# A change to a kernel

A Trainium2 kernel in raw Bass. Each change is traced through the code before it is run; then its result is given, and at the end why.

## The inputs

The reference program's inputs, by name, type and shape:

~~~text
x: float32 [50000, 128]
src: int32 [25000]
dst: int32 [25000]
edge_attr_128: float32 [25000, 128]
edge_type_8: int32 [25000]
edge_weight: float32 [25000]
L0_gnn_w1a: float32 [128, 64]
L0_gnn_b1a: float32 [64]
L0_gnn_w1b: float32 [64, 64]
L0_gnn_b1b: float32 [64]
L0_gnn_w2a: float32 [64, 256]
L0_gnn_b2a: float32 [256]
L0_gnn_w2b: float32 [256, 256]
L0_gnn_b2b: float32 [256]
L0_gnn_wl: float32 [256, 128]
L0_gnn_bl: float32 [128]
L1_gnn_bases: float32 [4, 128, 128]
L1_gnn_w_comp: float32 [8, 4]
L2_gnn_W: float32 [128, 128]
L2_gnn_bias: float32 [128]
L3_gnn_W: float32 [3, 128, 128]
L3_gnn_att_src: float32 [3, 128]
L3_gnn_att_dst: float32 [3, 128]
L3_gnn_W_e: float32 [3, 128, 128]
L3_gnn_att_edge: float32 [3, 128]
L3_gnn_bias: float32 [3, 128]
L3_gnn_ln_gamma: float32 [3, 128]
L3_gnn_ln_beta: float32 [3, 128]
~~~

## The kernel

This version passes the check below. Parts that the changes do not touch are left out, as marked.

~~~python
from contextlib import ExitStack
import numpy as np
import concourse.bass as bass
from concourse import mybir
F32 = mybir.dt.float32
I32 = mybir.dt.int32
BF16 = mybir.dt.bfloat16
ALU = mybir.AluOpType
ACT = mybir.ActivationFunctionType
AXX = mybir.AxisListType.X
N = 50000
E = 25000
D = 128
H = 64
CE = 127
G4 = 4
ROWP = 100
CHUNKS = 2 * ROWP
USED = -(-E // CE)
AG = CHUNKS // G4
SLOTS = 128 * CHUNKS
GN = 128 * G4
DG = -(-N // GN)
NPAD = DG * GN
XW = D + 4
# ... lines 26 to 35 left out
NR = 3
XR = 6
L = 3
NODES = L * DG
# ... lines 40 to 52 left out
def gat_plan():
    plan, at, n = [], 0.0, 0
    for layer in range(L):
# ... lines 56 to 58 left out
        begun, first, a, open_to, end = at, len(plan), 0, 0, AG + (5 if last else 4)
# ... lines 60 to 95 left out
def wait(eng, sem, value):
    if not isinstance(value, int) or value > 0:
        eng.wait_ge(sem, value)
class Chain:
    def __init__(self, eng, sem, per):
        self.eng, self.sem, self.per, self.j = eng, sem, per, per
# ... lines 102 to 116 left out
class Net:
# ... lines 118 to 120 left out
    def scope(self, phase):
        ctx = ExitStack()
        nc = self.nc
        def sb(name, shape, dt=F32):
            return ctx.enter_context(nc.sbuf_tensor(f"{phase}_{name}", shape, dt))
        def ps(name, shape=(128, 512)):
            return ctx.enter_context(nc.psum_tensor(f"{phase}_{name}", list(shape), F32))
        sems = []
        def sem(name):
            sems.append(nc.alloc_semaphore(name=f"{phase}_{name}"))
            return sems[-1]
# ... lines 132 to 135 left out
        return ctx, sb, ps, sem
    def part(self, name):
        mem = ExitStack()
        nc = self.nc
        def sb(n, shape, dt=F32):
            return mem.enter_context(nc.sbuf_tensor(f"{name}_{n}", shape, dt))
        def ps(n, shape=(128, 512)):
            return mem.enter_context(nc.psum_tensor(f"{name}_{n}", list(shape), F32))
        return mem, sb, ps
    def allocate(self, ctx):
        nc = self.nc
        self.begun = ctx.enter_context(nc.semaphore("begun"))
        self.got = ctx.enter_context(nc.semaphore("got"))
        self.x_copied = ctx.enter_context(nc.semaphore("x_copied"))
        def sb(name, shape, dt=F32):
            return ctx.enter_context(nc.sbuf_tensor(name, shape, dt))
        def dram(name, rows, width, dt=F32):
            return nc.dram_tensor(name, (rows, width), dt, kind="Internal").ap()
        self.ident = sb("ident", [128, 128])
# ... lines 155 to 161 left out
        self.end = sb("end", [ROWP, 256])
# ... lines 163 to 172 left out
        self.eps = sb("eps", [128, 1])
# ... lines 174 to 185 left out
    def allocate_early(self, ctx):
        nc = self.nc
        def sb(name, shape, dt=F32):
            return ctx.enter_context(nc.sbuf_tensor(name, shape, dt))
# ... lines 190 to 212 left out
    def hold(self, eng, *waits):
        waits = [(sem, v if isinstance(v, int) else eng.to_reg(v)) for sem, v in waits]
        eng.wait_ge(self.begun, 1)
        for sem, value in waits:
# ... lines 217 to 223 left out
    def weights_parts(self, sb, ps, sem):
# ... lines 225 to 231 left out
        p_t = ps("p_t"); p_w = ps("p_w"); p_c = ps("p_c"); p_x = ps("p_x"); mean2 = sb("mean2", [128, 6]); even = sem("even")
# ... lines 233 to 268 left out
        def fill(pool):
            nc.gpsimd.memset(self.ident[:], 0.0).then_inc(ready, 1)
            nc.gpsimd.memset(ones[:], 1.0).then_inc(ready, 1)
            nc.gpsimd.memset(self.eps[:], EPS).then_inc(ready, 1)
            nc.gpsimd.memset(spread[:, 3, :], 0.0).then_inc(zeroed, 1)
            nc.gpsimd.memset(begin[:], 0.0).then_inc(self.begun, 1)
# ... lines 275 to 280 left out
        def fold(dve):
# ... lines 282 to 310 left out
            nc.vector.tensor_scalar(self.wgam[:], self.ident[:], -1.0 / D, gcol[:, 2:3], ALU.add, ALU.mult).then_inc(kept, 1)
            dve.wait_ge(made, 1)
            nc.vector.tensor_copy(self.wc[:].rearrange("p a b -> p (a b)"), p_w[:, 0:2 * D]).then_inc(kept, 1)
            nc.vector.tensor_tensor(self.bc[:], p_w[:, 2 * D:3 * D], self.bc[:], ALU.add).then_inc(kept, 1)
# ... lines 315 to 335 left out
        def turn(pe):
# ... lines 337 to 342 left out
            nc.tensor.transpose(p_x[:, 3 * D:4 * D], wgr[:], self.ident[:]).then_inc(turned, 1)
# ... lines 344 to 360 left out
    def segments_parts(self, sb, ps, sem):
# ... lines 362 to 377 left out
        halves = lambda x: x.rearrange("p (j k) -> p j k", j=2)
# ... lines 379 to 412 left out
        def tell(pool):
# ... lines 414 to 420 left out
            nc.gpsimd.memset(self.end[:], 0.0).then_inc(told, 1)
            nc.gpsimd.memset(start[:], 0.0).then_inc(told, 1)
            nc.gpsimd.memset(self.startneg[:], 0.0).then_inc(told, 1)
        def find(dve):
            count = [0]
            def after(ins):
                count[0] += 1
                ins.then_inc(v, 1)
                dve.wait_ge(v, count[0])
# ... lines 430 to 435 left out
            nc.vector.tensor_scalar(halves(row[:, 1])[:, :, 1:128], cur, float(N - 1), None, ALU.min).then_inc(dst_row, 1)
# ... lines 437 to 442 left out
            nc.vector.tensor_tensor(at(start), cur, halves(dstf[:, 0:RE]), ALU.not_equal).then_inc(v, 1)
            nc.vector.tensor_tensor(at(self.end), cur, halves(dstf[:, 2:RE + 2]), ALU.not_equal).then_inc(v, 1)
            nc.vector.tensor_copy(halves(row[:, 0])[:, :, 1:128], halves(raw[:, 0])).then_inc(v, 1)
            nc.vector.tensor_copy(halves(row[:, 3])[:, :, 1:128], halves(wr[:])).then_inc(v, 1)
            nc.vector.tensor_copy(halves(row[:, 4])[:, :, 1:128], halves(raw[:, 1])).then_inc(v, 1)
            count[0] += 5
            dve.wait_ge(v, count[0])
            nc.vector.tensor_scalar(self.notend[:], self.end[:], -1.0, 1.0, ALU.mult, ALU.add).then_inc(v, 1)
            nc.vector.tensor_scalar(self.startneg[:], start[:], -BIG, None, ALU.mult).then_inc(v, 1)
            nc.vector.tensor_scalar(halves(row[:, 2])[:, :, 1:128], cur, float(-FAR), None, ALU.add).then_inc(v, 1)
            nc.vector.tensor_tensor(tmp[:], self.end[:], pos[:], ALU.mult).then_inc(v, 1)
# ... lines 454 to 507 left out
    def phase_start(self):
        nc = self.nc
        ctx, sb, ps, sem = self.scope("st")
        with ctx:
            w_load, w_store, w_fill, w_fold, w_turn, ready = self.weights_parts(sb, ps, sem)
            g_load, g_store, g_fill, g_find, g_turn = self.segments_parts(sb, ps, sem)
# ... lines 514 to 558 left out
    def slot_gathers(self, pool, ring, sem, arrived, turned, taken):
        nc, a = self.nc, self.a
        mapped = sem("g_mapped")
        begun = self.dense_begun
        done = [0]
        def after_ticks(ops):
            wait(pool, begun, min(done[0] // PACE + 1, DG))
# ... lines 566 to 612 left out
    def norm_apply(self, out, rows, rs, nb, tiles=range(G4)):
        for j in tiles:
            last = self.nc.scalar.activation(out[:, j, :], rows[:, j, :], ACT.Identity,
                                             bias=nb[:, j:j + 1], scale=rs[:, j:j + 1])
# ... lines 617 to 619 left out
    def dense_part(self, block, sem, pool_program):
        nc, a = self.nc, self.a
        mem, sb, ps = self.part("de")
        with mem:
# ... lines 624 to 676 left out
            def _(pe):
                def step(k, u):
# ... lines 679 to 721 left out
                    if live(k, u, 7, DG):
                        pe.wait_ge(s["act_x3t"], i - 6)
                        wait(pe, s["act_h0"], i - 7)
                        self.gat_rows(x3t, p_h, 0).then_inc(s["pe_h0"], 1)
                steps(pe, DG, 7, step, 3)
            @block.scalar
            def _(act):
                def step(k, u):
# ... lines 730 to 738 left out
                    if live(k, u, 1, DG):
# ... lines 740 to 742 left out
                        nc.scalar.activation(ht[:], p_b[:, 0:256], ACT.Relu, bias=self.b1b2[:]).then_inc(s["act_b"], 1)
# ... lines 744 to 756 left out
                    if live(k, u, 6, DG):
                        w = (u - 6) % UN
                        act.wait_ge(s["dve_ss2"], i - 5)
                        nc.scalar.activation(sd2[:, w], ss2[:, w], ACT.Sqrt, bias=self.eps[:], scale=1.0 / D).then_inc(s["act_sd2"], 1)
                    if live(k, u, 0, DG):
                        act.wait_ge(s["pe_a"], i + 1)
                        wait(act, s["pe_b"], i)
                        nc.scalar.activation(ha[:], p_a[:, 0:256], ACT.Relu, bias=self.b1a2[:]).then_inc(s["act_a"], 1)
# ... lines 765 to 769 left out
                    if live(k, u, 3, DG):
                        w = (u - 3) % UN
                        act.wait_ge(s["dve_inv"], i - 2)
                        nc.scalar.activation(rs[:, w], inv[:, w], ACT.Sqrt).then_inc(s["act_rs"], 1)
                    if live(k, u, 5, DG):
# ... lines 775 to 778 left out
                        nc.scalar.activation(x3[:, w % 2], v[:, w % 2], ACT.Square).then_inc(s["act_sq"], 1)
# ... lines 780 to 872 left out
        for w, sem in enumerate(sems):
# ... lines 874 to 879 left out
    def gin1_part(self, block, sem, xs, arrived, turned, taken):
        nc, a = self.nc, self.a
        mem, sb, ps = self.part("g1")
        with mem:
# ... lines 884 to 962 left out
            def _(act):
                def step(k, u):
                    i = UN * k + u
                    if live(k, u, 3, AG):
                        act.wait_ge(s["pe_a"], i - 2)
                        wait(act, s["pe_b"], i - 3)
                        nc.scalar.activation(ha[:], p_a[0:H, :], ACT.Relu, bias=self.b1a[:]).then_inc(s["act_a"], 1)
                    if live(k, u, 4, AG):
                        act.wait_ge(s["pe_b"], i - 3)
                        act.wait_ge(s["dve_b"], i - 3)
                        nc.scalar.activation(self.hidden(i - 4), p_b[0:H, :], ACT.Relu, bias=self.b1b[:]).then_inc(s["act_b"], 1)
# ... lines 974 to 977 left out
                def after(ins):
                    count[0] += 1
                    ins.then_inc(s["mix"], 1)
                    dve.wait_ge(s["mix"], count[0])
# ... lines 982 to 1037 left out
    def phase_dense_gin1(self):
        nc = self.nc
        ctx, sb, ps, sem = self.scope("dg")
# ... lines 1041 to 1047 left out
    def phase_gin2(self):
        nc = self.nc
        ctx, sb, ps, sem = self.scope("g2")
        with ctx:
# ... lines 1052 to 1157 left out
            def _(act):
                def step(k, u):
                    i = UN * k + u
                    def rectify(t):
                        if live(k, u, 3, AG):
                            act.wait_ge(s["pe_c"], 2 * (i - 3) + t + 1)
                            wait(act, s["pe_o"], i - 4)
                            nc.scalar.activation(hh[:, (u - 3) % 2, t, :], (p_c0, p_c1)[t][:], ACT.Relu,
                                                 bias=self.b2a[:, t:t + 1]).then_inc(s["act_c"], 1)
# ... lines 1167 to 1175 left out
                    if live(k, u, 6, AG):
                        w = (u - 6) % UN
                        act.wait_ge(s["dve_inv"], i - 5)
                        nc.scalar.activation(rs[:, w], inv[:, w], ACT.Sqrt).then_inc(s["act_rs"], 1)
# ... lines 1180 to 1183 left out
                    if i == term_steps[3] + 3:
                        act.wait_ge(fin, 2)
                        nc.scalar.activation(self.dis[:], tmp[:, 1, :], ACT.Sqrt).then_inc(root, 1)
# ... lines 1187 to 1191 left out
                def after(ins):
                    count[0] += 1
                    ins.then_inc(mix, 1)
                    dve.wait_ge(mix, count[0])
# ... lines 1196 to 1289 left out
    def phase_rgcn(self):
        nc = self.nc
        ctx, sb, ps, sem = self.scope("rg")
        with ctx:
# ... lines 1294 to 1365 left out
            def _(act):
                def step(k, u):
# ... lines 1368 to 1406 left out
                    if live(k, u, 6, AG):
# ... lines 1408 to 1410 left out
                        nc.scalar.activation(sd[:, w], ss[:, w], ACT.Sqrt, bias=self.eps[:], scale=1.0 / D).then_inc(s["act_sd"], 1)
# ... lines 1412 to 1420 left out
                    if live(k, u, 5, AG):
# ... lines 1422 to 1424 left out
                        nc.scalar.activation(sq[:, w % 2], r[:, w], ACT.Square).then_inc(s["act_sq"], 1)
# ... lines 1426 to 1429 left out
            def _(dve):
                parts = Chain(dve, sem("parts"), 4)
                def step(k, u):
# ... lines 1433 to 1464 left out
                    if live(k, u, 6, AG):
                        w = (u - 6) % UN
                        dve.wait_ge(s["act_sd"], i - 5)
# ... lines 1468 to 1480 left out
                    if live(k, u, 5, AG):
                        w = (u - 5) % UN
                        dve.wait_ge(s["act_sq"], i - 4)
                        wait(dve, s["act_sd"], i - 5 - UN + 1)
                        nc.vector.tensor_reduce(ss[:, w], sq[:, w % 2], AXX, ALU.add).then_inc(s["dve_ss"], 1)
                written_out(AG, 8, step)
    def gat_rows(self, xt, p_h, layer, tiles=range(G4)):
        for j in tiles:
            last = self.nc.tensor.matmul(p_h[:, j // 2, (j % 2) * XW:(j % 2 + 1) * XW], xt[:, j * D:(j + 1) * D],
                                         self.wx[:, layer, :], start=True, stop=True)
        return last
    def mean_squares(self, p_q, sq):
        for j in range(G4):
            last = self.nc.tensor.matmul(p_q[:, j:j + 1], sq[:, j * D:(j + 1) * D], self.mean_col[:], start=True, stop=True)
        return last
    def over(self, col, width):
        return col.rearrange("p (c o) -> p c o", o=1).to_broadcast([128, col.shape[1], width])
    def gat_rows_out(self, rows, p_h, inv=None, half=(0, 1)):
        for b in half:
            t = p_h[:, b, 0:2 * XW].rearrange("p (b f) -> p b f", b=2)
            if inv is None:
                last = self.nc.vector.tensor_copy(rows[:, 2 * b:2 * b + 2, :], t)
            else:
                last = self.nc.vector.tensor_tensor(rows[:, 2 * b:2 * b + 2, :], t, self.over(inv[:, 2 * b:2 * b + 2], XW), ALU.mult)
        return last
# ... lines 1506 to 1510 left out
    def phase_gcn(self):
        nc = self.nc
        ctx, sb, ps, sem = self.scope("gc")
        with ctx:
# ... lines 1515 to 1523 left out
            names = ("pe_t", "dve_s", "pe_g", "dve_b", "dve_v", "act_sq", "dve_ss", "act_sd", "dve_rs", "act_x3",
# ... lines 1525 to 1555 left out
            def _(pe):
                def step(k, u):
                    i = UN * k + u
                    if live(k, u, 1, AG):
                        f, w = (u - 1) % UN, (u - 1) % 2
                        self.hold(pe, (garr[f], self.ring_rows(k + (0 if u < 1 else 1), i - 1)), (s["dve_s"], i - 2))
                        for j in range(G4):
                            t = nc.tensor.transpose(p_t[:, w, j * D:(j + 1) * D], ring[:, f, j, :], self.ident[:])
                        t.then_inc(s["pe_t"], 1)
                    if live(k, u, 7, AG):
                        self.hold(pe, (s["act_x3"], i - 6), (s["act_x"], i - 7))
                        for j in range(G4):
                            t = nc.tensor.transpose(p_x[:, j * D:(j + 1) * D], x3[:, (u - 7) % UN, j, :], self.ident[:])
# ... lines 1569 to 1576 left out
                    if live(k, u, 7, AG):
                        pe.wait_ge(s["act_x"], i - 6)
                        wait(pe, s["act_h"], i - 7)
                        self.gat_rows(x3t, p_h, 0).then_inc(s["pe_h"], 1)
                written_out(AG, 7, step)
            @block.scalar
            def _(act):
                def step(k, u):
                    i = UN * k + u
                    if live(k, u, 5, AG):
# ... lines 1587 to 1589 left out
                        nc.scalar.activation(sd[:, w], ss[:, w], ACT.Sqrt, bias=self.eps[:], scale=1.0 / D).then_inc(s["act_sd"], 1)
# ... lines 1591 to 1611 left out
                    if live(k, u, 4, AG):
# ... lines 1613 to 1615 left out
                        nc.scalar.activation(sq[:, u % 2], v[:, w], ACT.Square).then_inc(s["act_sq"], 1)
                written_out(AG, 8, step)
            @block.vector
            def _(dve):
                def step(k, u):
# ... lines 1621 to 1646 left out
                    if live(k, u, 5, AG):
                        w = (u - 5) % UN
                        dve.wait_ge(s["act_sd"], i - 4)
                        wait(dve, s["act_x3"], i - 5 - UN + 1)
                        nc.vector.reciprocal(rs[:, w], sd[:, w]).then_inc(s["dve_rs"], 1)
                    if live(k, u, 4, AG):
                        w = u % UN
                        dve.wait_ge(s["act_sq"], i - 3)
                        wait(dve, s["act_sd"], i - 4 - UN + 1)
                        nc.vector.tensor_reduce(ss[:, w], sq[:, u % 2], AXX, ALU.add).then_inc(s["dve_ss"], 1)
                written_out(AG, 5, step)
    def phase_gats(self):
        nc = self.nc
        plan = gat_plan()
        ctx, sb, ps, sem = self.scope("t")
        with ctx:
            nh = sb("nh", [128, NR, G4, XW]); nnt = sb("nnt", [D, 2, GN]); nsq = sb("nsq", [D, 2, GN])
            nsd = sb("nsd", [128, 2, G4]); ninv = sb("ninv", [128, 2, G4])
            ah = sb("ah", [128, NR, G4, XW]); fl = sb("fl", [128, UN, GN], BF16)
            tt = sb("tt", [D, 2, GN]); ant = sb("ant", [D, 2, GN]); asq = sb("asq", [D, 2, GN])
            asd = sb("asd", [128, 2, G4]); ainv = sb("ainv", [128, 2, G4])
            own = sb("own", [128, CHUNKS]); fill = sb("fill", [ROWP, 256]); base = sb("base", [ROWP, 256])
            ownend = sb("ownend", [ROWP, 256]); lo = sb("lo", [ROWP, 256]); tm = sb("tm", [ROWP, 256])
            fwd = sb("fwd", [ROWP, 256]); bwd = sb("bwd", [ROWP, 256]); mx = sb("mx", [ROWP, 256]); ex = sb("ex", [ROWP, 2, 256])
            edge = sb("edge", [1, 2, ROWP + 1]); in2 = sb("in2", [ROWP, 2]); one = sb("one", [1, 128])
            run0 = edge[:, 1]; runf = sb("runf", [1, ROWP + 1]); runb = sb("runb", [1, ROWP + 1])
# ... lines 1673 to 1679 stand in the diff
            got = [sem(f"got{b}") for b in range(len(BATCHES))]
            hn = sb("hn", [128, 2, 3, G4, XW])
            nhn, ahn = hn[:, 0], hn[:, 1]
            held = hn[:].rearrange("p a b j f -> p (a b) (j f)")[:, :, 0:GN].rearrange("p r (j f) -> p r j f", f=D)
# ... lines 1684 to 1690 left out
            xa_bet, xa_y, xa_sq, xa_ss, xa_sd, xa_inv, xa_act, xa_dve = (
                sem(n) for n in ("xa_bet", "xa_y", "xa_sq", "xa_ss", "xa_sd", "xa_inv", "xa_act", "xa_dve"))
            pe_nt, act_nt, act_nq, pe_nq, pe_nh, dve_ninv, dve_nhn = (
                sem(n) for n in ("pe_nt", "act_nt", "act_nq", "pe_nq", "pe_nh", "dve_ninv", "dve_nhn"))
# ... lines 1695 to 1700 stand in the diff
            idp = self.ident[0:ROWP, 0:ROWP]
            halves = lambda x: x.rearrange("q (p j) -> q j p", j=2)
            msg = lambda c: self.msgs[:, c, 0:D]
            NB = len(BATCHES) - 1
            SLOT2 = (L - 1) * AG
            roots = {}
            for n, a, w in plan:
                if n is not None and 0 <= n - 2 < NODES:
                    roots["n", n - 2] = len(roots) + 1
                if a is not None and 0 <= a[1] - 3 < AG:
                    roots["a", a[0] * AG + a[1] - 3] = len(roots) + 1
            batch_of = lambda g: [b for b, (r0, r1) in enumerate(BATCHES) if 2 * r0 <= g * G4 < 2 * r1][0]
            chunks_of = lambda b: min(USED, 2 * BATCHES[b][1]) - 2 * BATCHES[b][0]
            node_item = lambda i: i - FIRST2 if FIRST2 <= i < NODES else None
            n_item = lambda k: 0 <= k < DG
            a_item = lambda k: 0 <= k < AG
            block = ctx.enter_context(nc.Block())
            first_tick = [min(t for t, (n, a, w) in enumerate(plan) if w is not None and w[0] == layer) - 2 for layer in range(L)]
            piece_tick = {}
            for t, (n, a, w) in enumerate(plan):
                if w is not None and w[1] is not None:
                    piece_tick.setdefault((w[0], w[1]), t)
            def after_items(layer, b, count):
                seen, t, what, value = 0, first_tick[layer], "nodes", 0
                while seen < count and t < piece_tick[layer, b] - 2:
                    n, a, w = plan[t]
                    if n is not None and n < NODES:
                        seen, what, value = seen + 1, "nodes", n + 1
                    if a is not None and a[1] <= AG:
                        seen = seen + 1
                        if n is None and a[1] > 0:
# ... lines 1732 to 1763 left out
            def _(sp):
                def nodes(i):
                    if i < NODES:
                        layer, g = divmod(i, DG)
                        wait(sp, pe_nt, i - NR + 1)
                        if layer > 0:
                            sp.wait_ge(nout[(i - DG) % 3], 16 * ((i - DG) // 3 + 1))
                        sp.dma_start(nh[:, i % NR], self.nodes(self.th[layer], 0, g)).then_inc(narr[i % NR], 16)
                    if FIRST2 <= i - 1 < NODES:
# ... lines 1773 to 1775 left out
                    if 0 <= i - 4 < FIRST2:
                        layer, g = divmod(i - 4, DG)
                        sp.wait_ge(dve_nhn, i - 4 + 1)
                        sp.dma_start(self.nodes(self.th[layer + 1], 0, g), nhn[:, (i - 4) % 3]).then_inc(nout[(i - 4) % 3], 16)
                    if FIRST2 <= i - 5 < NODES:
# ... lines 1781 to 1785 left out
                def load(layer, g):
                    s = layer * AG + g
                    wait(sp, dve_aw, s - NR + 1)
                    if layer > 0:
                        sp.wait_ge(aout[(s - AG) % 3], 16 * ((s - AG) // 3 + 1))
                    sp.dma_start(ah[:, s % NR], self.slots(self.th[layer], 0, g)).then_inc(aarr[s % NR], 16)
                    wait(sp, dve_as, s - UN + 1)
# ... lines 1793 to 1814 left out
                for n, a, w in plan:
                    if n is not None:
                        nodes(n)
                    if a is not None:
                        sums(*a)
                for u in range(XR):
                    sp.wait_ge(xout[u], 16 * ((DG - u + XR - 1) // XR))
                    sp.wait_ge(xput[u], 16 * sum(len(self.filled(g)) for g in range(u, AG, XR)))
            @block.tensor
            def _(pe):
                def nodes(i):
# ... lines 1826 to 1834 stand in the diff
                        pe.wait_ge(act_nq, g + 1)
                        wait(pe, act_sd, roots["n", g] - 1)
                        self.mean_squares(p_q, nsq[:, g % 2]).then_inc(pe_nq, 1)
                        pe.wait_ge(act_nt, g + 1)
                        if g >= FIRST2:
                            k = g - FIRST2
                            if k < 2:
                                pe.wait_ge(dve_nhn, FIRST2)
                            wait(pe, xn_y, k - 1)
                            for j in range(G4):
                                t = nc.tensor.matmul(p_nh[:, k % 2, j * D:(j + 1) * D], nnt[:, g % 2, j * D:(j + 1) * D], self.wgam[:],
# ... lines 1846 to 1853 stand in the diff
                        s = layer * AG + g
                        pe.wait_ge(dve_aw, s + 1)
                        wait(pe, dve_as, s)
                        for j in range(G4):
                            t = nc.tensor.transpose(p_at[:, j * D:(j + 1) * D], msg(g * G4 + j), self.ident[:])
                        t.then_inc(pe_at, 1)
                    if 0 <= i - 3 < AG:
                        g = i - 3
                        s = layer * AG + g
                        pe.wait_ge(act_aq, s + 1)
                        wait(pe, act_sd, roots["a", s] - 1)
                        self.mean_squares(p_q, asq[:, s % 2]).then_inc(pe_aq, 1)
                        pe.wait_ge(act_at, s + 1)
                        if layer == L - 1:
                            if g < 2:
                                pe.wait_ge(dve_ahn, SLOT2)
                            wait(pe, xa_y, g - 1)
                            for j in range(G4):
                                t = nc.tensor.matmul(p_ah[:, g % 2, j * D:(j + 1) * D], ant[:, s % 2, j * D:(j + 1) * D], self.wgam[:],
                                                     start=True, stop=True)
                            t.then_inc(pe_ah, 1)
                        else:
                            wait(pe, dve_ahn, s)
                            self.gat_rows(ant[:, s % 2], p_ah, layer + 1).then_inc(pe_ah, 1)
                def own_weights(layer, part):
# ... lines 1879 to 1887 stand in the diff
                        nc.tensor.transpose(p_w[0:1, 0:ROWP], fill[:, 0:1], idp).then_inc(pe_k, 1)
                    if part == 2:
                        pe.wait_ge(dve_k, k + 3)
                        nc.tensor.matmul(p_w[0:ROWP, 128:129], run0[0:1, 1:ROWP + 1], one[0:1, 0:1], start=True, stop=True).then_inc(pe_k, 1)
                def weights(layer, b, part):
                    r0, r1 = BATCHES[b]
                    nr = r1 - r0
                    rows, idr = slice(r0, r1), self.ident[r0:r1, r0:r1]
                    seen = layer * LAYER_K + OWN_K + BATCH_K * b + part
                    if part == 0:
# ... lines 1898 to 1901 left out
                        for j in range(2):
                            t = nc.tensor.matmul(p_w[rows, j * 128:(j + 1) * 128],
                                                 halves(self.msgs[:, :, D])[:, j, rows], self.ident[:], start=True, stop=True)
                        t.then_inc(pe_k, 1)
                    if part == 1:
                        pe.wait_ge(dve_k, seen)
                        nc.tensor.transpose(p_w[0:1, 256:256 + nr], fwd[rows, 255:256], idr)
                        nc.tensor.transpose(p_w[0:1, 384:384 + nr], bwd[rows, 0:1], idr).then_inc(pe_k, 1)
                    if part == 2:
                        pe.wait_ge(dve_k, seen)
                        nc.tensor.matmul(p_w[rows, 0:1], runf[0:1, r0:r1], one[0:1, 0:1], start=True, stop=True)
                        nc.tensor.matmul(p_w[rows, 1:2], runb[0:1, r0 + 1:r1 + 1], one[0:1, 0:1], start=True, stop=True).then_inc(pe_k, 1)
                    if part == 3 and b > 0:
                        pe.wait_ge(dve_k, seen)
                        nc.tensor.transpose(p_w[0:1, 8:8 + nr], mx[rows, 0:1], idr).then_inc(m_out, 1)
                    if part == 4:
                        pe.wait_ge(dve_k, seen)
                        nc.tensor.transpose(p_w[0:1, 256:256 + nr], fwd[rows, 255:256], idr)
                        nc.tensor.transpose(p_w[0:1, 384:384 + nr], bwd[rows, 0:1], idr).then_inc(pe_k, 1)
                    if part == 5:
                        pe.wait_ge(dve_k, seen)
                        nc.tensor.matmul(p_w[rows, 0:1], runs[0:1, r0:r1], one[0:1, 0:1], start=True, stop=True)
                        nc.tensor.matmul(p_w[rows, 1:2], runq[0:1, r0 + 1:r1 + 1], one[0:1, 0:1], start=True, stop=True).then_inc(pe_k, 1)
                    if part == 6:
                        pe.wait_ge(dve_k, seen)
                        if b > 0:
                            nc.tensor.transpose(p_w[0:1, 400:400 + nr], fwd[rows, 0:1], idr)
                        for n, x in enumerate((ex[rows, 0], ex[rows, 1], fwd[rows])):
                            for j in range(2):
                                t = nc.tensor.transpose(p_w[:, (2 * n + j) * 64:(2 * n + j) * 64 + nr], x[:, j * 128:(j + 1) * 128], idr)
                        t.then_inc(pe_k, 1)
                    if part == 7 and b > 0:
                        pe.wait_ge(fac_in, NB * layer + b)
                        nc.tensor.matmul(p_w[:, 508:509], one[0:1, :], fac[:], start=True, stop=True).then_inc(fac_pe, 1)
                for n, a, w in plan:
                    if n is not None:
                        nodes(n)
                    if a is not None:
                        sums(*a)
                    if w is not None:
                        if w[1] is None:
# ... lines 1943 to 1946 left out
            def _(act):
                def node_square(k):
                    act.wait_ge(xn_y, k + 1)
                    wait(act, xn_ss, k)
                    nc.scalar.activation(sqy[:, 0], xn[:, k % XR], ACT.Square).then_inc(xn_sq, 1)
                def node_root(k):
                    act.wait_ge(xn_ss, k + 1)
                    wait(act, xn_inv, k - 2)
                    nc.scalar.activation(sdn[:, k % 3], ssn[:, k % 3], ACT.Sqrt, bias=self.eps[:], scale=1.0 / D).then_inc(xn_sd, 1)
# ... lines 1956 to 1960 left out
                def slot_square(k):
                    act.wait_ge(xa_y, k + 1)
                    wait(act, xa_ss, k)
                    nc.scalar.activation(sqy[:, 1], held[:, k % XR], ACT.Square).then_inc(xa_sq, 1)
                def slot_root(k):
                    act.wait_ge(xa_ss, k + 1)
                    wait(act, xa_inv, k - 2)
                    nc.scalar.activation(sda[:, k % 3], ssa[:, k % 3], ACT.Sqrt, bias=self.eps[:], scale=1.0 / D).then_inc(xa_sd, 1)
# ... lines 1969 to 1973 left out
                def nodes(i):
                    k = i - 2 - FIRST2
                    if n_item(k - 1):
                        node_square(k - 1)
                    if 0 <= i - 1 < NODES:
                        g = i - 1
# ... lines 1980 to 1992 stand in the diff
                        node_result(k - 2)
                def sums(layer, i):
                    last = layer == L - 1
                    bias = self.cxt[:, layer:layer + 1]
# ... lines 1997 to 2006 left out
                    if 0 <= i - 2 < AG:
                        s = layer * AG + i - 2
                        act.wait_ge(dve_as, s + 1)
                        wait(act, pe_ah, s - 1)
                        nc.scalar.activation(ant[:, s % 2], tt[:, s % 2], ACT.Identity, bias=bias).then_inc(act_at, 1)
                        nc.scalar.activation(asq[:, s % 2], tt[:, s % 2], ACT.Square, bias=bias).then_inc(act_aq, 1)
                    if 0 <= i - 3 < AG:
# ... lines 2014 to 2020 stand in the diff
                        if a_item(k - 2):
                            slot_result(k - 2)
                    elif 0 <= i - 4 < AG:
                        g = i - 4
# ... lines 2025 to 2035 left out
                for n, a, w in plan:
                    if n is not None:
                        nodes(n)
                    if a is not None:
                        sums(*a)
                    if w is not None and w[1] is not None:
                        weights(*w)
            @block.vector
            def _(dve):
                count = [0]
                def after(ins):
                    count[0] += 1
                    ins.then_inc(v, 1)
                    dve.wait_ge(v, count[0])
# ... lines 2050 to 2052 left out
                def node_row(k, g):
                    dve.wait_ge(xn_bet, k + 1)
                    for j in range(G4):
                        y = nc.vector.scalar_tensor_tensor(out=xn[:, k % XR, j, :], in0=p_nh[:, k % 2, j * D:(j + 1) * D],
                                                           scalar=ninv[:, g % 2, j:j + 1], in1=xn[:, k % XR, j, :],
# ... lines 2058 to 2092 left out
                def nodes(i):
# ... lines 2094 to 2100 left out
                    if 0 <= i - 2 < NODES:
                        g = i - 2
                        dve.wait_ge(act_sd, roots["n", g])
                        if n_item(k):
                            wait(dve, xn_y, k - 1)
                            nc.vector.reciprocal(ninv[:, g % 2], nsd[:, g % 2]).then_inc(dve_ninv, 1)
                            dve.wait_ge(pe_nh, g + 1)
                            dve.wait_ge(dve_ninv, g + 1)
                            node_row(k, g)
# ... lines 2110 to 2119 stand in the diff
                    if last:
                        if a_item(k - 2):
                            slot_scale(k - 2)
                        if a_item(k):
                            slot_beta(k)
                        if a_item(k - 1):
                            slot_sum(k - 1)
                    if 0 <= i - 1 < AG:
# ... lines 2128 to 2130 left out
                        if g > 0:
                            dve.wait_ge(dve_as, s)
# ... lines 2133 to 2142 left out
                        nc.vector.tensor_tensor_scan(tt[:, s % 2], fl[:, s % UN], p_at[:], first, ALU.mult, ALU.add).then_inc(dve_as, 1)
                    if i < AG:
                        s = layer * AG + i
                        dve.wait_ge(act_aw, s + 1)
                        dve.wait_ge(aarr[s % NR], 16 * (s // NR + 1))
                        for j in range(G4):
                            c = i * G4 + j
                            m = nc.vector.scalar_tensor_tensor(out=msg(c), in0=ah[:, s % NR, j, 0:D], scalar=self.w_self[:, c:c + 1],
                                                               in1=msg(c), op0=ALU.mult, op1=ALU.add)
                        m.then_inc(dve_aw, 1)
                    if 0 <= i - 3 < AG:
                        s = layer * AG + k
                        dve.wait_ge(act_sd, roots["a", s])
                        if last:
                            wait(dve, xa_y, k - 1)
                            nc.vector.reciprocal(ainv[:, s % 2], asd[:, s % 2]).then_inc(dve_ainv, 1)
# ... lines 2159 to 2163 left out
                        nc.vector.reciprocal(ainv[:, s % 2], asd[:, s % 2]).then_inc(dve_ainv, 1)
# ... lines 2165 to 2168 left out
                        self.gat_rows_out(ahn[:, s % 3], p_ah, ainv[:, s % 2]).then_inc(dve_ahn, 1)
                def own_weights(layer, part):
                    pe0 = layer * LAYER_PE
                    if part == 0:
                        if layer == 0:
                            nc.vector.memset(one[:], 1.0).then_inc(v, 1)
                            nc.vector.tensor_scalar(endneg[:], self.end[:], -BIG, None, ALU.mult).then_inc(v, 1)
# ... lines 2176 to 2184 left out
                        dve.wait_ge(v, count[0])
                        wait(dve, act_att, layer * AG)
                        after(nc.vector.scalar_tensor_tensor(out=own[:], in0=self.att_s[:, :, 0], scalar=self.ca[:, layer:layer + 1],
                                                             in1=self.att_s[:, :, 2], op0=ALU.add, op1=ALU.add))
# ... lines 2189 to 2197 stand in the diff
                                                       op0=ALU.mult, op1=ALU.add).then_inc(dve_k, 1)
                    if part == 2:
                        dve.wait_ge(pe_k, pe0 + 2)
                        after(nc.vector.tensor_copy(edge[:, 0, 0:ROWP], p_w[0:1, 0:ROWP]))
                        nc.vector.tensor_tensor_scan(run0[:, 0:ROWP][:, ::-1], self.flag_rows[:, 1, ::-1], edge[:, 0, 0:ROWP][:, ::-1], 0.0,
                                                     ALU.mult, ALU.add).then_inc(dve_k, 1)
                    if part == 3:
                        dve.wait_ge(pe_k, pe0 + 3)
                        after(nc.vector.tensor_copy(in2[:, 0:1], p_w[0:ROWP, 128:129]))
# ... lines 2207 to 2210 left out
                def weights(layer, b, part):
# ... lines 2212 to 2217 left out
                    edges = lambda: p_w[0:1, 256:512].rearrange("o (n p) -> o n p", n=2)[:, :, 0:nr]
                    if part == 1:
                        dve.wait_ge(pe_k, turned + 1)
                        dve.wait_ge(dve_k, known)
                        after(nc.vector.tensor_tensor(tm[rows], p_w[rows, 0:256], base[rows], ALU.add))
                        after(nc.vector.scalar_tensor_tensor(out=lo[rows], in0=tm[rows], scalar=0.2, in1=tm[rows], op0=ALU.mult, op1=ALU.max))
                        after(nc.vector.tensor_tensor(tm[rows], lo[rows], ownend[rows], ALU.max))
                        after(nc.vector.tensor_tensor_scan(fwd[rows], self.startneg[rows], tm[rows], -BIG, ALU.add, ALU.max))
                        nc.vector.tensor_tensor_scan(bwd[rows, ::-1], endneg[rows, ::-1], tm[rows, ::-1], -BIG,
# ... lines 2227 to 2234 left out
                    if part == 3:
                        dve.wait_ge(pe_k, turned + 3)
                        dve.wait_ge(dve_k, known + 1)
                        after(nc.vector.tensor_copy(in2[rows], p_w[rows, 0:2]))
# ... lines 2239 to 2242 left out
                        after(nc.vector.tensor_tensor(mx[rows], fwd[rows], bwd[rows], ALU.max))
                        after(nc.vector.tensor_tensor(ex[rows, 0], lo[rows], mx[rows], ALU.subtract))
                        nc.vector.tensor_tensor(ex[rows, 1], ownend[rows], mx[rows], ALU.subtract).then_inc(dve_k, 1)
                    if part == 4:
                        if b > 0:
                            dve.wait_ge(m_out, nb)
                            after(nc.vector.tensor_tensor(gap[:], runf[:, r0:r0 + 1], p_w[0:1, 8:9], ALU.subtract))
                            nc.vector.tensor_scalar(gap[:], gap[:], 0.0, None, ALU.min).then_inc(gap_in, 1)
                        dve.wait_ge(act_k, len(BATCHES) * layer + b + 1)
                        after(nc.vector.tensor_tensor(tm[rows], ex[rows, 0], ex[rows, 1], ALU.add))
                        after(nc.vector.tensor_tensor_scan(fwd[rows], self.goes[rows], tm[rows], 0.0, ALU.mult, ALU.add))
                        nc.vector.tensor_tensor_scan(bwd[rows, ::-1], self.notend[rows, ::-1], tm[rows, ::-1], 0.0,
# ... lines 2255 to 2265 left out
                    if part == 6:
                        dve.wait_ge(pe_k, turned + 5)
                        dve.wait_ge(dve_k, known + 4)
                        after(nc.vector.tensor_copy(in2[rows], p_w[rows, 0:2]))
# ... lines 2270 to 2274 left out
                        after(nc.vector.tensor_tensor(fwd[rows], fwd[rows], tm[rows], ALU.subtract))
                        nc.vector.tensor_scalar(fwd[rows], fwd[rows], 1e-30, None, ALU.max).then_inc(dve_k, 1)
                    if part == 7:
                        dve.wait_ge(pe_k, turned + 6)
                        turn = lambda n: p_w[:, 128 * n:128 * (n + 1)].rearrange("q (j p) -> q j p", j=2)[:, :, 0:nr]
# ... lines 2280 to 2283 left out
                        if b > 0:
                            after(nc.vector.reciprocal(gap[:], p_w[0:1, 400:401]))
# ... lines 2286 to 2288 left out
                    if part == 8:
                        dve.wait_ge(fac_pe, nb)
                        nc.vector.tensor_copy(f_col[:], p_w[:, 508:509]).then_inc(f_done, 1)
                for n, a, w in plan:
                    if w is not None:
                        if w[1] is None:
# ... lines 2295 to 2297 left out
                    if n is not None:
                        nodes(n)
                    if a is not None:
# ... lines 2301 to 2342 left out
~~~

## The check

Each version is built for the chip and then run in the instruction-level simulator with its race detector on. The run must end, and the outputs must be finite and agree with the reference within bounds. A version can fail by a data race, a semaphore race, a deadlock, NaN or inf, wrong values, a read of memory that it has not written, or a refusal by the build. The simulator fills memory that was never written with NaN and refuses most reads of bytes that still belong to an earlier tile.

## Change 1, to the kernel above

~~~diff
--- before.py
+++ after.py
@@ -1673,7 +1673,8 @@
             runs = sb("runs", [1, ROWP + 1]); runq = sb("runq", [1, ROWP + 1]); gap = sb("gap", [1, 1]); fac = sb("fac", [1, 1])
             endneg = sb("endneg", [ROWP, 256]); openneg = sb("openneg", [ROWP, 256]); openrow = sb("openrow", [1, ROWP])
             f_col = sb("f_col", [128, 1]); carry = sb("carry", [128, 1])
-            p_nt, p_at, p_q, p_w = ps("p_nt"), ps("p_at"), ps("p_q"), ps("p_w")
+            p_nt, p_at, p_w = ps("p_nt", (128, 2, 512)), ps("p_at"), ps("p_w")
+            p_q = p_w[:, 504:504 + G4]
             p_nh = ps("p_nh", (128, 2, 512)); p_ah = ps("p_ah", (128, 2, 512))
             narr = [sem(f"narr{u}") for u in range(NR)]; aarr = [sem(f"aarr{u}") for u in range(NR)]; farr = [sem(f"farr{u}") for u in range(UN)]
             nout = [sem(f"nout{u}") for u in range(3)]; aout = [sem(f"aout{u}") for u in range(3)]
@@ -1695,6 +1696,7 @@
             act_aw, dve_aw, pe_at, dve_as, act_at, act_aq, pe_aq, pe_ah, dve_ainv, dve_ahn, act_att = (
                 sem(n) for n in ("act_aw", "dve_aw", "pe_at", "dve_as", "act_at", "act_aq", "pe_aq", "pe_ah", "dve_ainv", "dve_ahn", "act_att"))
             act_sd = sem("act_sd")
+            pe_nha, dve_nha = sem("pe_nha"), sem("dve_nha")
             pe_k, dve_k, act_k, v = sem("pe_k"), sem("dve_k"), sem("act_k"), sem("v")
             m_out, gap_in, gap_out, fac_in, fac_pe, f_done, carried = (
                 sem(n) for n in ("m_out", "gap_in", "gap_out", "fac_in", "fac_pe", "f_done", "carried"))
@@ -1826,9 +1828,9 @@
                     if 0 <= i - 1 < NODES:
                         g = i - 1
                         pe.wait_ge(narr[g % NR], 16 * (g // NR + 1))
-                        wait(pe, act_nq, g)
+                        wait(pe, act_nq, g - 1)
                         for j in range(G4):
-                            t = nc.tensor.transpose(p_nt[:, j * D:(j + 1) * D], nh[:, g % NR, j, 0:D], self.ident[:])
+                            t = nc.tensor.transpose(p_nt[:, g % 2, j * D:(j + 1) * D], nh[:, g % NR, j, 0:D], self.ident[:])
                         t.then_inc(pe_nt, 1)
                     if 0 <= i - 2 < NODES:
                         g = i - 2
@@ -1846,8 +1848,10 @@
                                                      start=True, stop=True)
                             t.then_inc(pe_nh, 1)
                         else:
+                            wait(pe, dve_nha, g)
+                            self.gat_rows(nnt[:, g % 2], p_nh, g // DG + 1, (0, 1)).then_inc(pe_nha, 1)
                             wait(pe, dve_nhn, g)
-                            self.gat_rows(nnt[:, g % 2], p_nh, g // DG + 1).then_inc(pe_nh, 1)
+                            self.gat_rows(nnt[:, g % 2], p_nh, g // DG + 1, (2, 3)).then_inc(pe_nh, 1)
                 def sums(layer, i):
                     if 0 <= i - 1 < AG:
                         g = i - 1
@@ -1879,9 +1883,10 @@
                     k = layer * LAYER_K
                     if part == 0:
                         pe.wait_ge(dve_k, k + 1)
+                        wait(pe, dve_as, layer * AG)
                         for n, x in enumerate((self.att_s[:, :, 2], own[:])):
                             for j in range(2):
-                                t = nc.tensor.transpose(p_w[0:ROWP, n * 256 + j * 128:n * 256 + (j + 1) * 128], halves(x)[:, j, :], self.ident[:])
+                                t = nc.tensor.transpose(p_at[0:ROWP, n * 256 + j * 128:n * 256 + (j + 1) * 128], halves(x)[:, j, :], self.ident[:])
                         t.then_inc(pe_k, 1)
                     if part == 1:
                         pe.wait_ge(dve_k, k + 2)
@@ -1980,13 +1985,13 @@
                         bias = self.cxt[:, g // DG:g // DG + 1]
                         act.wait_ge(pe_nt, g + 1)
                         wait(act, pe_nh, g - 1)
-                        nc.scalar.activation(nnt[:, g % 2], p_nt[:], ACT.Identity, bias=bias).then_inc(act_nt, 1)
-                        nc.scalar.activation(nsq[:, g % 2], p_nt[:], ACT.Square, bias=bias).then_inc(act_nq, 1)
+                        nc.scalar.activation(nnt[:, g % 2], p_nt[:, g % 2], ACT.Identity, bias=bias).then_inc(act_nt, 1)
+                        nc.scalar.activation(nsq[:, g % 2], p_nt[:, g % 2], ACT.Square, bias=bias).then_inc(act_nq, 1)
                     if 0 <= i - 2 < NODES:
                         g = i - 2
                         act.wait_ge(pe_nq, g + 1)
                         wait(act, dve_ninv, g - 1)
-                        nc.scalar.activation(nsd[:, g % 2], p_q[:, 0:G4], ACT.Sqrt, bias=self.eps[:]).then_inc(act_sd, 1)
+                        nc.scalar.activation(nsd[:, g % 2], p_q, ACT.Sqrt, bias=self.eps[:]).then_inc(act_sd, 1)
                     if n_item(k - 1):
                         node_root(k - 1)
                     if n_item(k - 2):
@@ -2014,7 +2019,7 @@
                         s = layer * AG + i - 3
                         act.wait_ge(pe_aq, s + 1)
                         wait(act, dve_ainv, s - 1)
-                        nc.scalar.activation(asd[:, s % 2], p_q[:, 0:G4], ACT.Sqrt, bias=self.eps[:]).then_inc(act_sd, 1)
+                        nc.scalar.activation(asd[:, s % 2], p_q, ACT.Sqrt, bias=self.eps[:]).then_inc(act_sd, 1)
                     if last:
                         if a_item(k - 1):
                             slot_root(k - 1)
@@ -2110,10 +2115,12 @@
                             return
                         wait(dve, dve_nhn, g - 1)
                         nc.vector.reciprocal(ninv[:, g % 2], nsd[:, g % 2]).then_inc(dve_ninv, 1)
-                        dve.wait_ge(pe_nh, g + 1)
                         wait(dve, nout[g % 3], 16 * (g // 3))
                         dve.wait_ge(dve_ninv, g + 1)
-                        self.gat_rows_out(nhn[:, g % 3], p_nh, ninv[:, g % 2]).then_inc(dve_nhn, 1)
+                        dve.wait_ge(pe_nha, g + 1)
+                        self.gat_rows_out(nhn[:, g % 3], p_nh, ninv[:, g % 2], (0,)).then_inc(dve_nha, 1)
+                        dve.wait_ge(pe_nh, g + 1)
+                        self.gat_rows_out(nhn[:, g % 3], p_nh, ninv[:, g % 2], (1,)).then_inc(dve_nhn, 1)
                 def sums(layer, i):
                     last = layer == L - 1
                     k = i - 3
@@ -2189,9 +2196,9 @@
                         nc.vector.tensor_tensor(own[:], own[:], self.deg[:, :, 1 + layer], ALU.add).then_inc(dve_k, 1)
                     if part == 1:
                         dve.wait_ge(pe_k, pe0 + 1)
-                        after(nc.vector.tensor_tensor(tm[:], p_w[0:ROWP, 0:256], self.end[:], ALU.mult))
+                        after(nc.vector.tensor_tensor(tm[:], p_at[0:ROWP, 0:256], self.end[:], ALU.mult))
                         after(nc.vector.tensor_tensor_scan(fill[:, ::-1], self.notend[:, ::-1], tm[:, ::-1], 0.0, ALU.mult, ALU.add))
-                        after(nc.vector.tensor_copy(mx[:], p_w[0:ROWP, 256:512]))
+                        after(nc.vector.tensor_copy(mx[:], p_at[0:ROWP, 256:512]))
                         after(nc.vector.scalar_tensor_tensor(out=lo[:], in0=mx[:], scalar=0.2, in1=mx[:], op0=ALU.mult, op1=ALU.max))
                         after(nc.vector.tensor_tensor(tm[:], lo[:], self.end[:], ALU.mult))
                         nc.vector.scalar_tensor_tensor(out=ownend[:], in0=self.notend[:], scalar=-BIG, in1=tm[:],
~~~

### Trace

1. The hunks, in order.
 - Hunk 1: `p_nt` grows to (128, 2, 512). The separate `p_q` bank goes, and `p_q` becomes `p_w[:, 504:508]`.
 - Hunk 2: new semaphores `pe_nha` and `dve_nha`.
 - Hunk 3: node transposes write `p_nt[:, g % 2]`; the wait loosens from `act_nq` g to g - 1.
 - Hunk 4: the node `gat_rows` splits into tiles (0, 1) and (2, 3), signalled by `pe_nha` and `pe_nh`.
 - Hunk 5: own-weights part 0 transposes into `p_at`, with a new wait on `dve_as`.
 - Hunks 6 and 7: ACT reads `p_nt[:, g % 2]` and the new `p_q`.
 - Hunk 8: DVE evacuates `p_nh` in halves, incrementing `dve_nha` then `dve_nhn`.
 - Hunk 9: DVE part 1 reads `p_at` instead of `p_w`.

2. PSUM space. Before: `p_nt`, `p_at`, `p_q`, `p_w` at one bank each, and `p_nh`, `p_ah` at two each, 8 in all. After: `p_nt` 2, `p_at` 1, `p_w` 1, `p_nh` 2, `p_ah` 2, again 8. It fits. `p_q` is now a slice of a tensor; `p_q[:, j:j + 1]` in `mean_squares` gives one fp32 column, and ACT takes the [128, 4] slice. Both operands are legal.

3. `p_nt` double buffering. At g = 0 and g = 1 the wait value is at most 0. At g = 2 PE waits `act_nq` >= 1, so ACT has squared node 0 out of slot 0; the Identity read stands ahead of the Square on ACT's strict FIFO. At g = NODES - 1 the wait is g - 1, the item two back, which used the same slot. ACT at g waits `pe_nt` >= g + 1. Could `nsq[:, g % 2]` be overwritten early? PE runs `mean_squares` of g - 2 in the tick before the transposes of g, and matmuls complete in program order, so `pe_nt` >= g + 1 covers that read. `nnt` is covered by `wait(act, pe_nh, g - 1)`, and `pe_nh` is on the later half. Closed.

4. Node halves. `gat_rows` puts tile j in `p_h[:, j // 2, ...]`: tiles 0, 1 in bank 0 and tiles 2, 3 in bank 1.
 - g = 0: PE writes bank 0, `pe_nha` = 1; writes bank 1, `pe_nh` = 1. DVE waits `pe_nha` >= 1 and reads half 0, `dve_nha` = 1; waits `pe_nh` >= 1 and reads half 1, `dve_nhn` = 1.
 - g = 1: PE waits `dve_nha` >= 1 before bank 0 and `dve_nhn` >= 1 before bank 1.
 PE on bank 1 and DVE on bank 0 touch different banks. At the change of layout, k < 2 waits `dve_nhn` >= FIRST2, and the last half-0 read precedes the last half-1 read on DVE's queue. `ninv` reuse is held by `wait(dve, dve_nhn, g - 1)`, and the store of `nhn` by `dve_nhn` >= g + 1. Each half waits on something one item earlier, so there is no cycle here.

5. Own weights in `p_at`. Could `wait(pe, dve_as, layer * AG)` hang? PE first waits `dve_k` >= k + 1, and DVE raises that only after `act_att` >= layer * AG, which follows the earlier layer's slots. For layer 1 that is 50 slots and `dve_as` = 50 is already due. For layer 0 the value is 0. Four transposes fill columns 0:512 of partitions 0:100; DVE part 1 waits `pe_k` and reads 0:256 and 256:512, each under `after`. The next writer of `p_at` is slot s of the layer, behind `dve_aw` >= s + 1, which DVE issues after its own-weights parts by the plan. `p_at` is safe.

6. `p_q` inside `p_w`, by bytes. Uses of `p_w` now: own parts 0:100 and 128; batch part 0 0:256; parts 1 and 4 256:256+nr and 384:384+nr; part 3 8:8+nr; part 6 up to 384, and 400:400+nr; `fac` at 508. The 64-column stride in part 6 bounds nr at 64, so the highest is at most 464 before 508. Columns 504:508 are used by nothing else, so there is no overwritten value. Written bits: `mean_squares` uses `start=True`, which clears the bits of the whole bank, but every printed matmul into `p_w` also starts its own group, so no partial sum is lost.

7. `p_q` inside `p_w`, by bank. Both now sit in one 2 KiB bank, and `p_q` spans all four quadrants. The Trainium skill's PSUM page says that two engines on one bank and quadrant at once collide even at disjoint columns, reads against reads included, and that the hardware does not arbitrate. What orders `mean_squares` against DVE's reads of `p_w`? For the node call PE waits only:
 `pe.wait_ge(act_nq, g + 1)` and `wait(pe, act_sd, roots["n", g] - 1)`.
 Both are ACT counters for the node stream. Neither follows the weights chain.

8. A middle trip. PE finishes batch part 0 and raises `pe_k`. DVE part 1 waits `pe_k` >= turned + 1 and runs `nc.vector.tensor_tensor(tm[rows], p_w[rows, 0:256], ...)`. In PE's next tick, `nodes(n)` comes before the weights part, since the loop calls `nodes`, `sums`, then weights. PE then writes `p_w[:, 504:508]` once ACT has squared that node; the `dve_k` wait for part 1 stands behind it in the queue. Could the DVE read be ordered by way of ACT? `act_nq` needs `pe_nt`, `pe_nh` of an older node and ACT's own queue. Those carry DVE progress from an earlier tick through `dve_nha` and `dve_nhn`, not this read. DVE runs the weights part of a tick before that tick's `nodes`, but PE's current `mean_squares` does not wait for that tick's DVE node work.

9. The second pair. ACT reads `p_q` in `nodes` after `pe_nq` >= g + 1 and `wait(act, dve_ninv, g - 1)`, the latter an older item. DVE can be reading `p_w[:, ...]` in part 7 meanwhile, and PE can go on to a weights matmul into `p_w` without waiting for `act_sd`, since parts 1 to 6 wait only for `dve_k`. So PE write against ACT read of the same bank is also unordered. Before the change `p_q` had a bank to itself and these pairs could not meet. Lines 1898 to 1901 may add waits to batch part 0; they cannot cover parts 1 to 6, whose waits are printed.

10. Weighing. Steps 2 to 6 close on space, semaphores, slots and bytes. Steps 7 to 9 leave PE, ACT and DVE on one bank with no order, repeated through every weights chain that overlaps the node or slot stream. Whether the detector judges by bank or only by bytes decides the result; by bytes this version would be clean. The forecast is a PSUM bank conflict between `mean_squares` (or ACT's root) in `p_w[:, 504:508]` and the weights chain's accesses of `p_w`.

Verdict before the run: it fails with a data race (chance of passing: 40 in 100).

### Result

The version failed with a data race.

~~~text
PsumBankConflict: PSUM bank conflict (core 0): PE WRITE(t_p_w) and the earlier Activation READ(t_p_w) both use PSUM bank 3, partitions 0-31, and nothing orders them: the earlier instruction is Activation instruction #3206 and engine PE is only synchronized with Activation instructions through #3203.
Prior Instruction I-36654 : ACT Activation wait:S[t_pe_nq]>=2 out=[dt.float32@t_nsd_set+4:[[8, 128], [1, 4]]] in=[dt.float32@t_p_w_set+504:[[512, 128], [1, 4]], dt.float32@eps_set:[[1, 128], [1, 1]], 1, 0] func=ActivationFunctionType.Sqrt  update:S[t_act_sd]++1
Current Instruction I-28234 :  PE Matmult wait:S[t_dve_k]>=2 out=[dt.float32@t_p_w_set:[[512, 1], [1, 100]]] in=[dt.float32@ident_set:[[128, 100], [1, 100]], dt.float32@t_fill_set:[[256, 100], [1, 1]]] start_tensor_calc=True stop_tensor_calc=True is_transpose=True tile_size=(128, 32) tile_position=(0, 0)  update:S[t_pe_k]++1
~~~

## Trying a fix

Step 9 found it: Activation #3206, the g = 1 root reading `p_w` from column 504, meets PE's own-weights part 1 transpose, which waits `dve_k` >= 2 and knows Activation only through #3203. The sums need a bank outside the weights chain; the free half of `p_nt` is one.

~~~diff
--- before.py
+++ after.py
@@ -1675,5 +1675,5 @@
             f_col = sb("f_col", [128, 1]); carry = sb("carry", [128, 1])
             p_nt, p_at, p_w = ps("p_nt", (128, 2, 512)), ps("p_at"), ps("p_w")
-            p_q = p_w[:, 504:504 + G4]
+            p_q = lambda b: p_nt[:, b, 0:G4]
             p_nh = ps("p_nh", (128, 2, 512)); p_ah = ps("p_ah", (128, 2, 512))
             narr = [sem(f"narr{u}") for u in range(NR)]; aarr = [sem(f"aarr{u}") for u in range(NR)]; farr = [sem(f"farr{u}") for u in range(UN)]
@@ -1706,10 +1706,13 @@
             NB = len(BATCHES) - 1
             SLOT2 = (L - 1) * AG
-            roots = {}
+            roots, roots_before, q_bank, q_free = {}, {}, {}, 0
             for n, a, w in plan:
+                if n is not None:
+                    roots_before[n], q_free = len(roots), n % 2
                 if n is not None and 0 <= n - 2 < NODES:
                     roots["n", n - 2] = len(roots) + 1
                 if a is not None and 0 <= a[1] - 3 < AG:
                     roots["a", a[0] * AG + a[1] - 3] = len(roots) + 1
+                    q_bank[a[0] * AG + a[1] - 3] = q_free
             batch_of = lambda g: [b for b, (r0, r1) in enumerate(BATCHES) if 2 * r0 <= g * G4 < 2 * r1][0]
             chunks_of = lambda b: min(USED, 2 * BATCHES[b][1]) - 2 * BATCHES[b][0]
@@ -1830,4 +1833,5 @@
                         pe.wait_ge(narr[g % NR], 16 * (g // NR + 1))
                         wait(pe, act_nq, g - 1)
+                        wait(pe, act_sd, roots_before[i])
                         for j in range(G4):
                             t = nc.tensor.transpose(p_nt[:, g % 2, j * D:(j + 1) * D], nh[:, g % NR, j, 0:D], self.ident[:])
@@ -1837,5 +1841,5 @@
                         pe.wait_ge(act_nq, g + 1)
                         wait(pe, act_sd, roots["n", g] - 1)
-                        self.mean_squares(p_q, nsq[:, g % 2]).then_inc(pe_nq, 1)
+                        self.mean_squares(p_q(g % 2), nsq[:, g % 2]).then_inc(pe_nq, 1)
                         pe.wait_ge(act_nt, g + 1)
                         if g >= FIRST2:
@@ -1867,5 +1871,5 @@
                         pe.wait_ge(act_aq, s + 1)
                         wait(pe, act_sd, roots["a", s] - 1)
-                        self.mean_squares(p_q, asq[:, s % 2]).then_inc(pe_aq, 1)
+                        self.mean_squares(p_q(q_bank[s]), asq[:, s % 2]).then_inc(pe_aq, 1)
                         pe.wait_ge(act_at, s + 1)
                         if layer == L - 1:
@@ -1992,5 +1996,5 @@
                         act.wait_ge(pe_nq, g + 1)
                         wait(act, dve_ninv, g - 1)
-                        nc.scalar.activation(nsd[:, g % 2], p_q, ACT.Sqrt, bias=self.eps[:]).then_inc(act_sd, 1)
+                        nc.scalar.activation(nsd[:, g % 2], p_q(g % 2), ACT.Sqrt, bias=self.eps[:]).then_inc(act_sd, 1)
                     if n_item(k - 1):
                         node_root(k - 1)
@@ -2020,5 +2024,5 @@
                         act.wait_ge(pe_aq, s + 1)
                         wait(act, dve_ainv, s - 1)
-                        nc.scalar.activation(asd[:, s % 2], p_q, ACT.Sqrt, bias=self.eps[:]).then_inc(act_sd, 1)
+                        nc.scalar.activation(asd[:, s % 2], p_q(q_bank[s]), ACT.Sqrt, bias=self.eps[:]).then_inc(act_sd, 1)
                     if last:
                         if a_item(k - 1):
~~~

At tick n, `p_nt` half n % 2 holds node n - 2, already squared, so both sums can use it. Its next transposes wait for every earlier root, and each sum waits for the root before it. DVE never touches `p_nt` in the printed lines, and PSUM stays at 8 banks. The new wait asks only for roots of earlier ticks, so a cycle is unlikely. Left-out readers of `p_q` or an unusual plan order remain the main risks. Chance of passing: 85 in 100.

The patched version passed the check.

The run confirms that the patched version passes the check; it was not run on a chip. This is a cure: the sums leave the bank of `p_w`, and the waits on earlier roots guard the reused half of `p_nt`. It gives up the place of `p_q` in `p_w` and the freedom of node transposes to start before those roots end. Double buffering, the split halves and the `p_at` move stay. No run tested a hunk alone.

## Why change 1 failed

The deciding rule is by bank and quadrant, and disjoint columns do not lift it; the message applies it and the Trainium skill's PSUM page states it. A separate `p_q` bank protected the passing kernel. That page measures TensorE writes overlapping ScalarE reads as a collision error with wrong data, so a chip can give wrong results when the two coincide (not run).

The trace in hindsight. Step 9 decided it: PE "can go on to a weights matmul into `p_w` without waiting for `act_sd`". The reported instruction is a transpose in `own_weights`, waiting on `dve_k` in the same way. Step 7 is false in two details. It calls both counters node-stream counters, but `act_sd` also counts the slot roots (`roots["a", s]`). Its "Neither follows the weights chain" is too wide: the root waits for an older `dve_ninv`, which DVE raises after its weights parts of earlier ticks, as step 8 allows. The parts of the current tick are still not covered, so the conclusion stands. Step 6's list of uses of `p_w` leaves out batch parts 2 and 5, which write columns 0 and 1; these lie far from 504:508, so its result stands. Recounted: 8 banks, AG = 50, and 464 as a bound on the columns used before 508 all hold. Step 10's doubt, bank or bytes, is settled: by bank. Step 8's PE against DVE pair on `p_q` is not the reported one; no run shows it, and the patched version cannot have it, since `p_q` has left `p_w`. Step 5 leaned on unprinted `act_att` increments and on the unprinted plan; the patched version keeps that move and passed.

To carry over. When a small PSUM tile is folded into unused columns of another tile's bank, check every pair of accesses by different engines to that bank and quadrant for a semaphore path. Disjoint columns do not separate them.
